# A change to a kernel

A Trainium2 kernel in raw Bass. Each change is traced through the code before it is run; then its result is given, and at the end why.

## The inputs

The reference program's inputs, by name, type and shape:

~~~text
L0_attn_hidden_states: float32 [8, 512, 512]
L0_attn_w_qkv: float32 [1536, 512]
L0_attn_w_o: float32 [512, 512]
L0_ffn_gate_W_packed: int32 [4096, 256]
L0_ffn_gate_scales: float32 [4096, 16]
L0_ffn_up_W_packed: int32 [4096, 256]
L0_ffn_up_scales: float32 [4096, 16]
L0_ffn_down_W_packed: int32 [512, 2048]
L0_ffn_down_scales: float32 [512, 128]
~~~

## The kernel

This version passes the check below. Parts that the changes do not touch are left out, as marked.

~~~python
import concourse.bass as bass
from concourse import mybir
F32 = mybir.dt.float32
F32R = mybir.dt.float32r
I32 = mybir.dt.int32
F16 = mybir.dt.float16
ALU = mybir.AluOpType
ACT = mybir.ActivationFunctionType
P = 128
BATCH, SEQ, HID = 8, 512, 512
HEADS = 16
HD = HID // HEADS
# ... lines 13 to 15 left out
KC = HID // P
TT = SEQ // P
GROUPS = HEADS // 4
TOK = BATCH * SEQ
MASKED = -1e30
PCOL = [0, 128, 384, 768]
TCOL = [0, 512, 896, 1280]
# ... lines 23 to 26 left out
class Plan:
    def __init__(self, nc):
        self.nc, self.at, self.where = nc, (nc.sbuf_base + 63) // 64 * 64, {}
    def __call__(self, name, shape, dtype, over=None, skip=0):
# ... lines 31 to 33 left out
        offset = self.where[over] + skip if over else self.at
        if not over:
            self.at += (size + 31) // 32 * 32
        self.where[name] = offset
        return self.nc.alloc_sbuf_tensor_at(name, shape, dtype, offset=offset)
def wait_apart(eng, passed, semaphore, value):
    eng.wait_ge(semaphore, value)
    eng.sem_inc(passed, 1)
def f32(ap):
    return ap.bitcast(F32)
def attention_phase(nc, bank, xT_dram, x_dram, wqkvT, woT, tri, ident_dram, x1_dram, x1T_dram, qk_dram):
    plan = Plan(nc)
    w_h = plan("w_h", [P, KC, 3 * HID], F32R)
    w_l = plan("w_l", [P, KC, 3 * HID], F32R)
    wo_h = plan("wo_h", [P, KC, HID], F32R)
    wo_l = plan("wo_l", [P, KC, HID], F32R)
    x_h = plan("x_h", [P, KC, SEQ], F32R)
    x_l = plan("x_l", [P, KC, SEQ], F32R)
    xs = plan("xs", [P, 2, SEQ], F32)
    qk_stage = plan("qk_stage", [P, 2, SEQ], F32)
    q_st = plan("q_st", [P, 2, 4, SEQ], F32R)
    k_st = plan("k_st", [P, 2, 4, SEQ], F32R)
    v_pad = plan("v_pad", [P, TT, HEADS, P], F32R)
    probs = plan("probs", [P, 4, PW], F32)
    w_stage = plan("w_stage", [P, 2, 4 * HID], F32, over="probs")
    pT_h = plan("pT_h", [P, TW], F32R)
    pT_l = plan("pT_l", [P, TW], F32R)
    lo_part = plan("lo_part", [64, SEQ], F32)
    a_sum = plan("a_sum", [P, SEQ], F32)
    a_h = plan("a_h", [P, KC, SEQ], F32R)
    a_l = plan("a_l", [P, KC, SEQ], F32R)
    y = plan("y", [P, TT, HID], F32)
    x1_stage = plan("x1_stage", [P, 2, 2, SEQ], F32)
    mask = plan("mask", [P, SEQ], F32)
    ident = plan("ident", [P, P], F32)
    neg_max = plan("neg_max", [P, 4, TT], F32)
    row_sum = plan("row_sum", [P, 4, TT], F32)
    row_inv = plan("row_inv", [P, 4, TT], F32)
    stats = plan("stats", [P, TT, 6], F32)
    mean_var = plan("mean_var", [P, TT, 2], F32)
    var_eps = plan("var_eps", [P, TT], F32)
    neg_half = plan("neg_half", [P, TT], F32)
    newton = plan("newton", [P, TT], F32)
    rstd = plan("rstd", [P, TT], F32)
    assert plan.at <= nc.sbuf_usable_end, plan.at
    proj_bank, s_bank, t_bank, o_bank = bank[0:2], bank[2:4], bank[4:6], bank[6:8]
    sem = lambda name: nc.alloc_semaphore("a_" + name)
# ... lines 81 to 85 left out
    x_high, x_split = sem("x_high"), sem("x_split")
    proj_done, proj_high, proj_free = sem("proj_done"), sem("proj_high"), sem("proj_free")
    qk_written = sem("qk_written")
    stack_loaded = [sem("stack_loaded0"), sem("stack_loaded1")]
    s_done, s_masked = sem("s_done"), sem("s_masked")
    exp_done, inv_done, norm_done = sem("exp_done"), sem("inv_done"), sem("norm_done")
    t_done, t_high, t_free = sem("t_done"), sem("t_high"), sem("t_free")
    pv_done, o_low, o_free = sem("pv_done"), sem("o_low"), sem("o_free")
    a_high, a_split = sem("a_high"), sem("a_split")
    y_loaded, y_stat, y_agg = sem("y_loaded"), sem("y_stat"), sem("y_agg")
    var_done, pow_done, newton_step, x1_done = sem("var_done"), sem("pow_done"), sem("newton_step"), sem("x1_done")
# ... lines 97 to 103 stand in the diff
        return (b * HEADS - (lag - s), s - lag + HEADS) if prev else None
    def pair_in(b, s, cur, prev):
        if s % 2:
            return None
        if s >= LAG_PAIR:
# ... lines 109 to 130 stand in the diff
                placed.setdefault(s, []).append((kind, n, use, high))
# ... lines 132 to 137 stand in the diff
    def use_base(b, cur, prev):
        if not prev:
            return PRE
# ... lines 141 to 153 stand in the diff
        with eng.Fori(1, BATCH - 1) as b:
            body(b, True, True, True)
        body(BATCH - 1, True, True, False)
        body(BATCH, False, True, False)
    SLOTS = HEADS
    block = nc.Block()
    with block as block:
        @block.sync
        def _(sp):
            def load_x(b, c):
                if c >= 2:
                    sp.wait_ge(x_split, b * KC + (c - 1))
                sp.dma_start(xs[:, c % 2, :], xT_dram[c * P:(c + 1) * P, bass.ts(b, SEQ)]).then_inc(x_loaded[c % 2], 16)
# ... lines 167 to 173 stand in the diff
                        part = j % 2 if which == 0 else j // 2
                        src = qk_dram[c % 2, which][:, part, :].rearrange("(g p) t -> p g t", g=4)
                        sp.dma_start(f32(dst[32 * j:32 * j + 32, c % 2, :, :]), src).then_inc(stack_loaded[c % 2], 16)
            load_x(0, 0)
            load_x(0, 1)
            for c in range(KC):
                if c >= 2:
                    sp.wait_ge(w_split, 2 * (c - 1))
                sp.dma_start(w_stage[:, c % 2, 0:3 * HID], wqkvT[c * P:(c + 1) * P, :]).then_inc(w_loaded[c % 2], 16)
                sp.dma_start(w_stage[:, c % 2, 3 * HID:], woT[c * P:(c + 1) * P, :]).then_inc(w_loaded[c % 2], 16)
            load_x(0, 2)
            load_x(0, 3)
            sp.dma_start(mask[:], tri).then_inc(const_loaded, 16)
            sp.dma_start(ident[:], ident_dram).then_inc(const_loaded, 16)
# ... lines 188 to 194 stand in the diff
                    for kind, c, use, _ in todo.get(s, []):
                        if kind in "qk":
# ... lines 197 to 212 stand in the diff
                    for t in X1T_SLOTS.get(s, ()):
                        if prev:
                            wait_apart(sp, passed, t_free, x1T_use(b, t, cur) + 3)
                            tok = (b - 1) * SEQ + t * P
                            for part in range(2):
# ... lines 218 to 224 stand in the diff
                        sp.dma_start(y[:], x_dram[bass.ts(b, SEQ), :].rearrange("(t p) h -> p t h", p=P)).then_inc(y_loaded, 16)
            batches(sp, body)
            sp.wait_ge(x1_stored, BATCH * 16)
            for stored in x1T_stored:
# ... lines 229 to 255 stand in the diff
                g, st = s % 4, s // 4 % 2
                n = max(P * (k + 1), FULL_RATE)
                pe.matmul(s_bank[k % 2][:, 0:n], q_st[:, st, g, k * P:(k + 1) * P], k_st[:, st, g, 0:n],
                          start=True, stop=True).then_inc(s_done, 1)
            def transpose_probs(use, count, h, k):
                if k == 0:
                    pe.wait_ge(norm_done, count * TT + TT)
                pe.wait_ge(t_free, use + 1)
                for i in range(k, TT):
                    last = pe.transpose(t_bank[k % 2][:, (i - k) * P:(i - k + 1) * P],
                                        probs[:, h % 4, PCOL[i] + k * P:PCOL[i] + (k + 1) * P], ident[:])
                last.then_inc(t_done, 1)
            def values(use, h, k):
                pe.wait_ge(t_free, use + 3)
                n = max(SEQ - k * P, FULL_RATE)
                out = o_bank[h // 2 % 2][:, SEQ - n:SEQ]
                col = TCOL[k] + SEQ - k * P - n
                pe.matmul(out, v_pad[:, k, h, :], pT_h[:, col:col + n],
                          start=(h % 2 == 0 and k == 0), stop=False, skip_group_check=True)
                pe.matmul(out, v_pad[:, k, h, :], pT_l[:, col:col + n],
                          start=False, stop=(h % 2 == 1 and k == TT - 1), skip_group_check=True).then_inc(pv_done, 1)
            def transpose_x1(use, t):
                pe.wait_ge(t_free, use + 1)
                for c in range(KC):
                    first = c // 2 * 256 + c % 2
                    last = pe.transpose(t_bank[t % 2][:, c * P:(c + 1) * P], y[:, t, first:first + 255:2], ident[:])
                last.then_inc(t_done, 1)
# ... lines 283 to 290 stand in the diff
                for s in range(SLOTS):
                    if cur and s % 4 == 0:
                        c = s // 4
                        pe.wait_ge(stack_loaded[c % 2], b * 256 + (c // 2 + 1) * 128)
# ... lines 295 to 305 stand in the diff
                                    pe.wait_ge(o_free, b * 8 + ((s - LAG_PV) // 2 + 1))
                                else:
                                    pe.wait_ge(o_free, b * 8 - ((LAG_PV - s) // 2 - 1))
                            use = (t_use(b, s - 1, k, cur, prev) if s else
                                   t_use(b - 1, SLOTS - 1, k, True, not isinstance(b, int) or b > 1))
                            values(use, v_head[1], k)
                        if t_head:
                            transpose_probs(t_use(b, s, k, cur, prev), *t_head, k)
                    if s == 9 and prev:
                        pe.wait_ge(x1_done, b * TT)
# ... lines 316 to 327 stand in the diff
            def copy(out, in_):
                return act.activation(out, in_, ACT.Copy)
            def x_part(b, c):
                act.wait_ge(x_loaded[c % 2], b * 32 + (c // 2 * 16 + 16))
                copy(x_h[:, c, :], xs[:, c % 2, :]).then_inc(x_high, 1)
            def project_high(nth, parity, kind, n, sent):
                act.wait_ge(proj_done, nth + 1)
                if kind in "qk":
                    act.wait_ge(qk_written, sent * 16)
                    copy(qk_stage[:, 0, :].bitcast(F32R), proj_bank[parity][:, :]).then_inc(proj_high, 1)
                else:
                    first = HEADS // 2 if kind == "v_second" else 0
                    v = proj_bank[parity][:, 0:HID // 2].rearrange("p (g e d) -> p e g d", e=2, d=HD)
                    dst = v_pad[:, n, first:first + HEADS // 2, :].rearrange("p (g e) n -> p e g n", e=2)
                    copy(dst[:, 0, :, 0:HD], v[:, 0, :, :])
                    copy(dst[:, 1, :, HD:2 * HD], v[:, 1, :, :]).then_inc(proj_high, 1)
            x_part(0, 0)
            x_part(0, 1)
            for c in range(KC):
                act.wait_ge(w_loaded[c % 2], 32 * (c // 2 + 1))
                copy(w_h[:, c, :], w_stage[:, c % 2, 0:3 * HID]).then_inc(w_high, 1)
                copy(wo_h[:, c, :], w_stage[:, c % 2, 3 * HID:]).then_inc(w_high, 1)
            x_part(0, 2)
            x_part(0, 3)
            act.wait_ge(zeroed, 1)
            for i, (kind, c) in enumerate((("q", 0), ("k", 0), ("q", 1), ("k", 1))):
                project_high(2 * i, 0, kind, c, i)
                project_high(2 * i + 1, 1, "v_first", i, None)
            def body(b, cur, prev, nxt):
                base, todo = use_base(b, cur, prev), projections(cur, prev, nxt)
                sent = b * 8 + 4
                for s in range(SLOTS):
                    e_head, t_head = head_in(b, s, LAG_EXP, cur, prev), head_in(b, s, LAG_T, cur, prev)
                    v_head, pair = head_in(b, s, LAG_PV, cur, prev), pair_in(b, s, cur, prev)
                    for k in range(TT):
                        if e_head:
                            count, h = e_head
                            n = P * (k + 1)
                            act.wait_ge(s_masked, count * TT + (k + 3))
# ... lines 367 to 369 left out
                        if t_head:
                            n = SEQ - k * P
                            act.wait_ge(t_done, t_use(b, s, k, cur, prev) + 1)
                            if v_head:
                                act.wait_ge(pv_done, v_head[0] * TT + (k + 1))
                            copy(pT_h[:, TCOL[k]:TCOL[k] + n], t_bank[k % 2][:, 0:n]).then_inc(t_high, 1)
                        if k == 0 and pair:
                            count, p = pair
# ... lines 378 to 383 stand in the diff
                            act.wait_ge(x1T_stored[t % 2], b * 64 - (64 - t // 2 * 32 - STORED_CREDIT))
                            copy(x1_stage[:, t % 2, 0, :].bitcast(F32R), t_bank[t % 2][:, :]).then_inc(t_high, 1)
                    group = group_in(b, s, cur, prev)
                    if group:
# ... lines 388 to 407 stand in the diff
            def low(out, whole, high):
                return dve.tensor_tensor(out, whole, high, ALU.subtract)
            dve.sem_inc(proj_free, CREDIT)
            dve.sem_inc(t_free, CREDIT)
            dve.sem_inc(s_masked, CREDIT)
            dve.sem_inc(o_free, CREDIT)
            for n in x1T_stored:
                dve.sem_inc(n, STORED_CREDIT)
            dve.memset(neg_half[:], -0.5)
            def x_part(b, c):
                dve.wait_ge(x_high, b * KC + (c + 1))
                low(x_l[:, c, :], xs[:, c % 2, :], f32(x_h[:, c, :])).then_inc(x_split, 1)
            x_part(0, 0)
            x_part(0, 1)
            for c in range(KC):
                dve.wait_ge(w_high, 2 * c + 1)
                low(w_l[:, c, :], w_stage[:, c % 2, 0:3 * HID], f32(w_h[:, c, :])).then_inc(w_split, 1)
                dve.wait_ge(w_high, 2 * c + 2)
                low(wo_l[:, c, :], w_stage[:, c % 2, 3 * HID:], f32(wo_h[:, c, :])).then_inc(w_split, 1)
            x_part(0, 2)
            x_part(0, 3)
            def project_low(high, parity, kind, n):
                dve.wait_ge(proj_high, high + 1)
                if kind in "qk":
                    low(qk_stage[:, 1, :].bitcast(F32R), proj_bank[parity][:, :], qk_stage[:, 0, :]).then_inc(proj_free, 1)
                else:
                    first = HEADS // 2 if kind == "v_second" else 0
                    v = proj_bank[parity][:, 0:HID // 2].rearrange("p (g e d) -> p e g d", e=2, d=HD)
                    dst = v_pad[:, n, first:first + HEADS // 2, :].rearrange("p (g e) n -> p e g n", e=2)
                    low(dst[:, 0, :, 64:64 + HD], v[:, 0, :, :], f32(dst[:, 0, :, 0:HD]))
                    low(dst[:, 1, :, 64 + HD:P], v[:, 1, :, :], f32(dst[:, 1, :, HD:2 * HD])).then_inc(proj_free, 1)
            for i, (kind, c) in enumerate((("q", 0), ("k", 0), ("q", 1), ("k", 1))):
                project_low(2 * i, 0, kind, c)
                project_low(2 * i + 1, 1, "v_first", i)
            dve.wait_ge(const_loaded, 32)
            def add_residual(b, use, parity, t):
                if t == 0:
                    dve.wait_ge(y_loaded, b * 16)
                dve.wait_ge(proj_done, use + 1)
                dve.tensor_tensor(y[:, t, :], proj_bank[parity][:, :], y[:, t, :], ALU.add).then_inc(proj_free, 1)
                dve.wait_ge(proj_free, use + 3)
                dve.bn_stats(stats[:, t, :], y[:, t, :]).then_inc(y_stat, 1)
                wait_apart(dve, passed, y_stat, b * TT - (TT - 1 - t))
                dve.bn_aggr(mean_var[:, t, :], stats[:, t, :]).then_inc(y_agg, 1)
            def body(b, cur, prev, nxt):
                base, todo = use_base(b, cur, prev), projections(cur, prev, nxt)
                for s in range(SLOTS):
                    n_head, t_head = head_in(b, s, LAG_NORM, cur, prev), head_in(b, s, LAG_T, cur, prev)
                    pair, group = pair_in(b, s, cur, prev), group_in(b, s, cur, prev)
                    if n_head:
                        count, h = n_head
                        dve.wait_ge(exp_done, count * TT + TT)
                        dve.reciprocal(row_inv[:, h % 4, :], row_sum[:, h % 4, :]).then_inc(inv_done, 1)
                    for k in range(TT):
                        if cur:
                            n = P * (k + 1)
                            if k == 0 and (s >= 4 or prev):
                                before = (t_use(b, s - 1, TT, cur, prev) if s else
                                          t_use(b - 1, SLOTS - 1, TT, True, not isinstance(b, int) or b > 1))
                                dve.wait_ge(t_done, before)
                            wait_apart(dve, passed, s_done, (b * HEADS + s) * TT + (k + 1))
                            dve.tensor_tensor_reduce(
                                probs[:, s % 4, PCOL[k]:PCOL[k] + n], s_bank[k % 2][:, 0:n], mask[:, SEQ - n:SEQ],
                                -SCALE, 3.0e38, ALU.add, ALU.min, neg_max[:, s % 4, k:k + 1]).then_inc(s_masked, 1)
                        if t_head:
                            n = SEQ - k * P
                            dve.wait_ge(t_high, t_use(b, s, k, cur, prev) + 1)
                            low(pT_l[:, TCOL[k]:TCOL[k] + n], t_bank[k % 2][:, 0:n],
                                f32(pT_h[:, TCOL[k]:TCOL[k] + n])).then_inc(t_free, 1)
                        if k == 0 and pair:
                            count, p = pair
                            dve.wait_ge(o_low, count + 1)
                            if p % 2 == 0 and (p or prev):
                                dve.wait_ge(a_high, (b * GROUPS + p // 2) if s >= LAG_PAIR else (b * GROUPS - (GROUPS - p // 2)))
# ... lines 482 to 487 stand in the diff
                            low(x1_stage[:, t % 2, 1, :].bitcast(F32R), t_bank[t % 2][:, :],
                                x1_stage[:, t % 2, 0, :]).then_inc(t_free, 1)
                    if group:
# ... lines 491 to 507 stand in the diff
                        dve.scalar_tensor_tensor(newton[:, :], newton[:, :], -0.5, rstd[:, :], ALU.mult,
                                                 ALU.mult).then_inc(newton_step, 1)
                        dve.wait_ge(newton_step, b * 3 - 1)
                        dve.scalar_tensor_tensor(rstd[:, :], newton[:, :], 1.5, rstd[:, :], ALU.add,
                                                 ALU.mult).then_inc(newton_step, 1)
                        dve.wait_ge(newton_step, b * 3)
                        for t in range(TT):
                            dve.tensor_scalar(y[:, t, :], y[:, t, :], mean_var[:, t, 0:1], rstd[:, t:t + 1],
                                              ALU.subtract, ALU.mult).then_inc(x1_done, 1)
            batches(dve, body)
        @block.gpsimd
        def _(pool):
            pool.memset(f32(pT_h[:]), 0.0)
            pool.memset(f32(pT_l[:]), 0.0)
            pool.memset(f32(v_pad[:]), 0.0).then_inc(zeroed, 1)
# ... lines 523 to 528 stand in the diff
                        for k in range(TT):
# ... lines 530 to 538 stand in the diff
NS = TOK // SUPER
ST = SUPER // TILE
SUB = TILE // P
GW = 256
NG = MLP // GW
STEPS = NG * ST
UNITS = 3
BLOCK = 32
C1, C2 = 0.7978845608028654, 0.044715
def feed_forward_phase(nc, bank, x1_dram, x1T_dram, packed, scales, out_dram):
    plan = Plan(nc)
    x_h = plan("bx_h", [P, KC, SUPER], F32R)
    x_l = plan("bx_l", [P, KC, SUPER], F32R)
    acc = plan("acc", [P, SUPER // P, HID], F32)
    wg = [plan(f"wg_{n}", [P, 2, KC, GW], F32R) for n in "hl"]
    wu = [plan(f"wu_{n}", [P, 2, KC, GW], F32R) for n in "hl"]
    wd = [plan(f"wd_{n}", [P, 2, 2, HID], F32R) for n in "hl"]
# ... lines 556 to 564 left out
    var_eps = plan("bvar_eps", [P, SUPER // P], F32)
    std = plan("bstd", [P, SUPER // P], F32)
    rstd = plan("brstd", [P, SUPER // P], F32)
    neg_mean = plan("neg_mean", [P, SUPER // P], F32)
    assert plan.at <= nc.sbuf_usable_end, plan.at
    g_bank, u_bank, d_bank = bank[0:2], bank[2:4], bank[4:8]
    sem = lambda name: nc.alloc_semaphore("b_" + name)
# ... lines 572 to 582 left out
    var_done, std_done, rstd_done = sem("var_done"), sem("std_done"), sem("rstd_done")
    out_made = sem("out_made")
    passed = sem("passed")
# ... lines 586 to 603 left out
    def weight_part(part, u, w, n):
        if u == 2:
            return wd[part][:, w, n, :]
        return (wg, wu)[u][part][:, w, n:KC:2, :]
# ... lines 608 to 610 left out
    with block as block:
        @block.sync
        def _(sp):
            def load_x(st, t):
                sp.wait_ge(u_done, st * (2 * STEPS) + (2 * t + 2))
                for part, dst in enumerate((x_h, x_l)):
                    src = x1T_dram[part].rearrange("(c p) t -> p c t", p=P)[:, :, bass.ds(st * SUPER + t * TILE, TILE)]
                    sp.dma_start(f32(dst[:, :, t * TILE:(t + 1) * TILE]), src).then_inc(x_loaded[t], 16)
            def load_acc(st, t):
                sp.wait_ge(out_stored[t], st * 16 + OUT_CREDIT)
                src = x1_dram[bass.ds(st * SUPER + t * TILE, TILE), :].rearrange("(a p) h -> p a h", p=P)
                sp.dma_start(acc[:, t * SUB:(t + 1) * SUB, :], src).then_inc(acc_loaded[t], 16)
            def load_unit(number, group, u, parity):
                sp.wait_ge(w_made, number * 2 + 2)
                loaded = unit_loaded[parity]
                if u < 2:
                    cols = bass.ts(group, GW)
                    sp.dma_start(half(codes[:, parity, :], u),
                                 packed[u][:, cols].rearrange("(c p) n -> p c n", p=P)).then_inc(loaded, 16)
                    for c in range(2):
                        src = scales[u][c * 8:(c + 1) * 8, cols].unsqueeze(1).broadcast_to([8, 16, GW])
                        sp.dma_start(scale[:, parity, c * GW:(c + 1) * GW], src).then_inc(loaded, 16)
                else:
                    sp.dma_start(codes[:, parity, :], packed[2][bass.ts(group, P), :]).then_inc(loaded, 16)
                    src = scales[2][bass.ts(group, 8), :].unsqueeze(1).broadcast_to([8, 16, HID])
                    sp.dma_start(scale[:, parity, :], src).then_inc(loaded, 32)
            for u in range(UNITS):
                load_unit(u, 0, u, u % 2)
            def body(st, group, pairs, all_steps, j, first):
                if first and j == 0:
                    for t in range(ST):
                        load_x(st, t)
# ... lines 643 to 646 left out
            def tail(st):
                for t in range(ST):
                    sp.wait_ge(out_made, st * (SUPER // P) + (t + 1) * SUB)
                    dst = out_dram[bass.ds(st * SUPER + t * TILE, TILE), :].rearrange("(a p) h -> p a h", p=P)
                    sp.dma_start(dst, acc[:, t * SUB:(t + 1) * SUB, :]).then_inc(out_stored[t], 16)
            steps(sp, tail, body)
            for t in range(ST):
                sp.wait_ge(out_stored[t], NS * 16 + OUT_CREDIT)
        @block.tensor
        def _(pe):
            def three(out, a, b, c, count, at, bt):
                pe.matmul(out, at(a[0]), bt(b[0]), start=(c == 0), stop=False)
                pe.matmul(out, at(a[0]), bt(b[1]), start=False, stop=False)
                return pe.matmul(out, at(a[1]), bt(b[0]), start=False, stop=(c == count - 1))
            def gate_up(step, w, t):
                for m in range(2):
                    pe.wait_ge(hid_done, step * 2 + (m + 1))
                    for weights, out, done in ((wg, g_bank[m], g_done), (wu, u_bank[m], u_done)):
                        for c in range(KC):
                            last = three(out[:, :], weights, (x_h, x_l), c, KC,
                                         lambda x: x[:, w, c, m * P:(m + 1) * P],
                                         lambda x: x[:, c, t * TILE:(t + 1) * TILE])
                        last.then_inc(done, 1)
            def down(step, w, parity):
                pe.wait_ge(inter_split, step * 2 + (2 + SPLIT_CREDIT))
                for q in range(SUB):
                    pe.wait_ge(d_added, step * SUB + (q + 1))
                    for m in range(2):
                        last = three(d_bank[q][:, :], inter, wd, m, 2,
                                     lambda x: x[:, parity, m, q * P:(q + 1) * P],
                                     lambda x: x[:, w, m, :])
                    last.then_inc(d_done, 1)
            def body(st, group, pairs, all_steps, j, first):
                g, t = j // ST, j % ST
                if first and g == 0:
# ... lines 682 to 685 left out
                if not (first and j == 0):
# ... lines 687 to 693 left out
        def _(act):
# ... lines 695 to 700 left out
            def body(st, group, pairs, all_steps, j, first):
                for m in range(2):
                    use = (all_steps + j) * 2 + m
                    h = hid[:, m, :]
                    act.wait_ge(g_done, use + 1)
                    act.wait_ge(inter_split, use + 1)
                    act.activation(h, g_bank[m][:, :], ACT.Square, scale=C2 ** 0.5).then_inc(square_done, 1)
                    act.wait_ge(poly_done, use + 1)
# ... lines 709 to 711 left out
                    act.wait_ge(hid_done, use + (1 + HID_CREDIT))
# ... lines 713 to 718 left out
            def tail(st):
                act.wait_ge(var_done, st + 1)
                act.activation(std[:, :], var_eps[:, :], ACT.Sqrt).then_inc(std_done, 1)
            steps(act, tail, body)
        @block.vector
        def _(dve):
# ... lines 725 to 733 left out
            def unpack(number, loads, u, parity):
                step = number * 5
                dve.wait_ge(unit_loaded[parity], loads * 48)
                dve.wait_ge(w_made, number * 2 + W_CREDIT)
                raw = codes[:, parity, :]
# ... lines 739 to 752 left out
                for n in range(2):
                    dve.wait_ge(w_split, number * 2 + (n + 1))
                    dve.scalar_tensor_tensor(w32[:, n, :], value[:, n, :], 2.0 ** 14, scale[:, parity, :],
# ... lines 756 to 762 left out
            def body(st, group, pairs, all_steps, j, first):
                for m in range(2):
                    use = (all_steps + j) * 2 + m
                    h = hid[:, m, :]
                    dve.wait_ge(square_done, use + 1)
                    dve.scalar_tensor_tensor(h, h, 1.0, g_bank[m][:, :], ALU.add, ALU.mult).then_inc(poly_done, 1)
                    for q in (2 * m, 2 * m + 1):
                        if not (first and j < 2):
                            if first and j < 6 and q == 0:
                                dve.wait_ge(acc_loaded[j - 2], st * 16 + 16)
                            add_down(all_steps + (j - 2), (j - 2) % ST, q)
                    dve.wait_ge(tanh_done, use + 1)
                    dve.scalar_tensor_tensor(h, h, 1.0, g_bank[m][:, :], ALU.add, ALU.mult).then_inc(gelu_done, 1)
                    dve.wait_ge(u_done, use + (1 + U_CREDIT))
                    dve.wait_ge(gelu_done, use + 1)
# ... lines 778 to 782 left out
            def tail(st):
# ... lines 784 to 790 left out
                for a in range(n):
                    wait_apart(dve, passed, stat_done, st * n + (a + 1))
                    dve.bn_aggr(mean_var[:, a, :], stats[:, a, :]).then_inc(agg_done, 1)
                dve.wait_ge(agg_done, st * n + n)
                dve.tensor_scalar(var_eps[:, :], mean_var[:, :, 1], EPS, None, ALU.add).then_inc(var_done, 1)
                dve.tensor_scalar(neg_mean[:, :], mean_var[:, :, 0], -1.0, None, ALU.mult)
                dve.wait_ge(std_done, st + 1)
                dve.reciprocal(rstd[:, :], std[:, :]).then_inc(rstd_done, 1)
            steps(dve, tail, body)
        @block.gpsimd
        def _(pool):
            def weight_low(number, u, w):
                for n in range(2):
                    pool.wait_ge(w_high, number * 2 + (n + 1))
                    pool.tensor_tensor(weight_part(1, u, w, n), half(w32[:, n, :], u),
                                       f32(weight_part(0, u, w, n)), ALU.subtract).then_inc(w_split, 1)
            for u in range(UNITS):
                weight_low(u, u, 0)
            def body(st, group, pairs, all_steps, j, first):
                for m in range(2):
                    pool.wait_ge(inter_high, (all_steps + j) * 2 + (m + 1))
                    pool.tensor_tensor(inter[1][:, j % 2, m, :], hid[:, m, :],
                                       f32(inter[0][:, j % 2, m, :]), ALU.subtract).then_inc(inter_split, 1)
# ... lines 814 to 816 left out
            def tail(st):
                wait_apart(pool, passed, rstd_done, st + 1)
                for a in range(SUPER // P):
                    pool.tensor_scalar(acc[:, a, :], acc[:, a, :], neg_mean[:, a:a + 1], rstd[:, a:a + 1],
                                       ALU.add, ALU.mult).then_inc(out_made, 1)
            steps(pool, tail, body)
def program(nc, a, out):
    def internal(name, shape):
        return nc.dram_tensor(name, shape, F32, kind="Internal").ap()
    x1_dram = internal("x1_scratch", [TOK, HID])
    x1T_dram = internal("x1T_scratch", [2, HID, TOK])
    qk_dram = internal("qk_scratch", [2, 2, P, 2, SEQ])
    bank = [nc.alloc_psum_tensor(f"bank{i}", [P, 512], F32) for i in range(8)]
# ... lines 830 to 833 left out
def kernel(L0_attn_hidden_states, L0_attn_w_qkv, L0_attn_w_o, L0_ffn_gate_W_packed, L0_ffn_gate_scales,
# ... lines 835 to 841 left out
    x = np.ascontiguousarray(np.asarray(L0_attn_hidden_states).reshape(TOK, HID))
    causal = np.zeros((P, SEQ), np.float32)
    causal[:, SEQ - P:][np.triu_indices(P, 1)] = MASKED
# ... lines 845 to 860 left out
    out = nc.dram_tensor("out", [TOK, HID], F32, kind="ExternalOutput").ap()
    program(nc, aps, out)
    result = run_bass_kernel_spmd(nc, [arrays], core_ids=[0])
    return result.results[0]["out"].reshape(BATCH, SEQ, HID)
~~~

## The check

Each version is built for the chip and then run in the instruction-level simulator with its race detector on. The run must end, and the outputs must be finite and agree with the reference within bounds. A version can fail by a data race, a semaphore race, a deadlock, NaN or inf, wrong values, a read of memory that it has not written, or a refusal by the build. The simulator fills memory that was never written with NaN and refuses most reads of bytes that still belong to an earlier tile.

## Change 1, to the kernel above

~~~diff
--- before.py
+++ after.py
@@ -97,7 +97,7 @@
     x1_stored = sem("x1_stored")
     x1T_stored = [sem("x1T_stored0"), sem("x1T_stored1")]
     passed = sem("passed")
-    LAG_EXP, LAG_NORM, LAG_T, LAG_PV, LAG_PAIR = 1, 2, 3, 4, 6
+    LAG_EXP, LAG_NORM, LAG_T, LAG_PV, LAG_PAIR, LAG_SPLIT = 1, 2, 3, 4, 6, 9
     def head_in(b, s, lag, cur, prev):
         if s >= lag:
             return (b * HEADS + (s - lag), s - lag) if cur and s - lag < HEADS else None
@@ -109,22 +109,24 @@
             return (b * 8 + (s - LAG_PAIR) // 2, (s - LAG_PAIR) // 2) if cur else None
         return (b * 8 - (LAG_PAIR - s) // 2, 8 - (LAG_PAIR - s) // 2) if prev else None
     def group_in(b, s, cur, prev):
-        if s % 4:
+        if s % 4 != 1:
             return None
-        if s >= 8:
-            return (b * GROUPS + (s - 8) // 4, (s - 8) // 4) if cur else None
-        return (b * GROUPS - (8 - s) // 4, GROUPS - (8 - s) // 4) if prev else None
+        if s >= LAG_SPLIT:
+            return (b * GROUPS + (s - LAG_SPLIT) // 4, (s - LAG_SPLIT) // 4) if cur else None
+        return (b * GROUPS - (LAG_SPLIT - s) // 4, GROUPS - (LAG_SPLIT - s) // 4) if prev else None
+    OUT_SLOT = 6
+    NEXT_SLOT = OUT_SLOT + TT
     def projections(cur, prev, nxt):
         plan_ = {}
         if cur:
             plan_ = {0: [("q", 2)], 1: [("k", 2)], 2: [("q", 3)], 3: [("k", 3)],
-                     4: [("v_second", 0), ("v_second", 1)], 5: [("v_second", 2)], 6: [("v_second", 3)]}
+                     4: [("v_second", 0), ("v_second", 1)], 5: [("v_second", 2), ("v_second", 3)]}
         if prev:
-            for s, t in ((5, 0), (6, 1), (7, 2), (7, 3)):
-                plan_.setdefault(s, []).append(("out", t))
+            for t in range(TT):
+                plan_[OUT_SLOT + t] = [("out", t)]
         if nxt:
-            for i, (kind, c) in enumerate((("q", 0), ("k", 0), ("q", 1), ("k", 1))):
-                plan_[12 + i] = [(kind, c), ("v_first", i)]
+            plan_.update({10: [("q", 0)], 11: [("k", 0)], 12: [("q", 1)], 13: [("k", 1)],
+                          14: [("v_first", 0), ("v_first", 1)], 15: [("v_first", 2), ("v_first", 3)]})
         placed, use, high = {}, 0, 0
         for s in sorted(plan_):
             for kind, n in plan_[s]:
@@ -132,6 +134,8 @@
                 use += 1
                 high += kind != "out"
         return placed
+    def split_after(todo, s, k):
+        return [work for i, work in enumerate(todo.get(s, ())) if (i + 1) * TT // len(todo[s]) == k + 1]
     def uses_before(slot, cur, prev, nxt):
         return sum(len(v) for s, v in projections(cur, prev, nxt).items() if s < slot)
     PRE = 8
@@ -141,13 +145,14 @@
         return b * 20 + 4 if cur else BATCH * 20 + 4 - 8
     def high_base(b):
         return b * 16 + PRE
-    X1T_SLOTS = {9: (0, 1), 10: (2, 3)}
+    NORM_SLOT = 10
+    X1T_SLOTS = {11: (0, 1), 12: (2, 3)}
     def t_use(b, s, k, cur, prev):
         if not prev:
             return (s - LAG_T) * TT + k
-        return b * 68 - 16 + s * TT + k + (4 if s > 10 else 2 if s > 9 else 0)
+        return b * 68 - 16 + s * TT + k + (4 if s > 12 else 2 if s > 11 else 0)
     def x1T_use(b, t, cur):
-        return b * 68 - 16 + ((40, 41, 46, 47)[t] if cur else 12 + t)
+        return b * 68 - 16 + ((48, 49, 54, 55)[t] if cur else 12 + t)
     CREDIT = 2
     def batches(eng, body):
         body(0, True, False, True)
@@ -167,7 +172,7 @@
             def write_qk(use, which, c):
                 sp.wait_ge(proj_free, use + 3)
                 sp.dma_start(qk_dram[c % 2, which], qk_stage[:]).then_inc(qk_written, 16)
-            def read_stacks(n, c, written):
+            def read_stacks(c, written):
                 wait_apart(sp, passed, qk_written, written * 16)
                 for which, dst in enumerate((q_st, k_st)):
                     for j in range(4):
@@ -188,7 +193,7 @@
             for i, (kind, c) in enumerate((("q", 0), ("k", 0), ("q", 1), ("k", 1))):
                 write_qk(2 * i, "qk".index(kind), c)
                 if kind == "k":
-                    read_stacks(1, c, 2 * c + 2)
+                    read_stacks(c, 2 * c + 2)
             def body(b, cur, prev, nxt):
                 base, todo = use_base(b, cur, prev), projections(cur, prev, nxt)
                 for s in range(SLOTS):
@@ -197,16 +202,13 @@
                             if kind == "q":
                                 wait_apart(sp, passed, stack_loaded[c % 2], b * 256 + (128 if c >= 2 else 256))
                             write_qk(base + use, "qk".index(kind), c)
-                    if s in (3, 7) and cur:
+                    if s % 4 == 3 and (cur if s < 8 else nxt):
                         wait_apart(sp, passed, s_done, (b * HEADS + s + 1) * TT)
-                        read_stacks(None, s // 4 + 2, b * 8 + (6 if s == 3 else 8))
-                    if s in (13, 15) and nxt:
-                        wait_apart(sp, passed, s_done, (b * HEADS + (12 if s == 13 else 16)) * TT)
-                        read_stacks(None, (s - 13) // 2, b * 8 + (10 if s == 13 else 12))
-                    if s == 8 and nxt:
-                        for k in range(KC):
-                            load_x(b + 1, k)
-                    if s == 9 and prev:
+                        read_stacks((s // 4 + 2) % 4, b * 8 + (6 + s // 4 * 2))
+                    if OUT_SLOT <= s + 1 < NEXT_SLOT and nxt:
+                        for c in (0, 1) if s + 1 == OUT_SLOT else (s + 2 - OUT_SLOT,) if s + 2 < NEXT_SLOT else ():
+                            load_x(b + 1, c)
+                    if s == NORM_SLOT + 1 and prev:
                         wait_apart(sp, passed, x1_done, b * TT)
                         sp.dma_start(x1_dram[bass.ts(b - 1, SEQ), :].rearrange("(t p) h -> p t h", p=P),
                                      y[:]).then_inc(x1_stored, 16)
@@ -218,7 +220,7 @@
                                 sp.dma_start(
                                     x1T_dram[part].rearrange("(c p) t -> p c t", p=P)[:, :, bass.ds(tok, P)],
                                     x1_stage[:, t % 2, part, :].rearrange("p (c t) -> p c t", c=KC)).then_inc(x1T_stored[t % 2], 16)
-                    if s == 11 and cur:
+                    if s == 13 and cur:
                         if prev:
                             wait_apart(sp, passed, t_done, x1T_use(b, 3, cur) + 1)
                             wait_apart(sp, passed, x1_stored, b * 16)
@@ -229,27 +231,27 @@
                 sp.wait_ge(stored, BATCH * TT // 2 * 32 + STORED_CREDIT)
         @block.tensor
         def _(pe):
-            def three(out, ah, al, bh, bl, at, bt):
-                for c in range(KC):
-                    pe.matmul(out, at(ah, c), bt(bh, c), start=(c == 0), stop=False)
-                    pe.matmul(out, at(ah, c), bt(bl, c), start=False, stop=False)
-                    last = pe.matmul(out, at(al, c), bt(bh, c), start=False, stop=(c == KC - 1))
-                return last
-            def project(use, parity, kind, n):
-                pe.wait_ge(proj_free, use + 1)
-                out = proj_bank[parity]
+            def project(use, parity, kind, n, c):
+                if c == 0:
+                    pe.wait_ge(proj_free, use + 1)
                 if kind in "qk":
-                    col = "qk".index(kind) * HID + n * P
-                    last = three(out[:, :], w_h, w_l, x_h, x_l, lambda w, k: w[:, k, col:col + P],
-                                 lambda x, k: x[:, k, :])
+                    out, left, right = proj_bank[parity][:, :], (w_h, w_l), (x_h, x_l)
+                    cols = slice(0, SEQ)
+                    first = "qk".index(kind) * HID + n * P
+                    rows = slice(first, first + P)
                 elif kind == "out":
-                    last = three(out[:, :], a_h, a_l, wo_h, wo_l, lambda a, k: a[:, k, n * P:(n + 1) * P],
-                                 lambda w, k: w[:, k, :])
+                    out, left, right = proj_bank[parity][:, :], (a_h, a_l), (wo_h, wo_l)
+                    rows, cols = slice(n * P, (n + 1) * P), slice(0, HID)
                 else:
-                    col = 2 * HID + (HID // 2 if kind == "v_second" else 0)
-                    last = three(out[:, 0:HID // 2], x_h, x_l, w_h, w_l, lambda x, k: x[:, k, n * P:(n + 1) * P],
-                                 lambda w, k: w[:, k, col:col + HID // 2])
-                last.then_inc(proj_done, 1)
+                    out, left, right = proj_bank[parity][:, 0:HID // 2], (x_h, x_l), (w_h, w_l)
+                    first = 2 * HID + (HID // 2 if kind == "v_second" else 0)
+                    rows, cols = slice(n * P, (n + 1) * P), slice(first, first + HID // 2)
+                passes = ((0, 0), (0, 1), (1, 0))
+                for i, (l, r) in enumerate(passes):
+                    last = pe.matmul(out, left[l][:, c, rows], right[r][:, c, cols],
+                                     start=(c == 0 and i == 0), stop=(c == KC - 1 and i == 2))
+                if c == KC - 1:
+                    last.then_inc(proj_done, 1)
             def scores(b, s, k):
                 use = (b * HEADS + s) * TT + k
                 pe.wait_ge(s_masked, use + 1)
@@ -283,8 +285,10 @@
             pe.wait_ge(w_split, 2 * KC)
             pe.wait_ge(x_split, KC)
             for i, (kind, c) in enumerate((("q", 0), ("k", 0), ("q", 1), ("k", 1))):
-                project(2 * i, 0, kind, c)
-                project(2 * i + 1, 1, "v_first", i)
+                for j in range(KC):
+                    project(2 * i, 0, kind, c, j)
+                for j in range(KC):
+                    project(2 * i + 1, 1, "v_first", i, j)
             pe.wait_ge(const_loaded, 32)
             def body(b, cur, prev, nxt):
                 base, todo = use_base(b, cur, prev), projections(cur, prev, nxt)
@@ -295,11 +299,18 @@
                     if cur and s == 4:
                         pe.wait_ge(proj_free, base + 2)
                     if cur and s == 12:
-                        pe.wait_ge(proj_free, base + uses_before(8, cur, prev, nxt) + 2)
+                        pe.wait_ge(proj_free, base + uses_before(OUT_SLOT, cur, prev, nxt) + 2)
+                    if s == OUT_SLOT and prev:
+                        pe.wait_ge(a_split, b * GROUPS)
+                    if s == NEXT_SLOT and nxt:
+                        pe.wait_ge(x_split, b * KC + 2 * KC)
+                    pieces = [(kind, n, use, c) for kind, n, use, _ in todo.get(s, []) for c in range(KC)]
                     t_head, v_head = head_in(b, s, LAG_T, cur, prev), head_in(b, s, LAG_PV, cur, prev)
                     for k in range(TT):
                         if cur:
                             scores(b, s, k)
+                        for kind, n, use, c in pieces[k * len(pieces) // TT:(k + 1) * len(pieces) // TT]:
+                            project(base + use, use % 2, kind, n, c)
                         if v_head:
                             if v_head[1] % 2 == 0 and k == 0:
                                 if s >= LAG_PV:
@@ -316,12 +327,6 @@
                     for t in X1T_SLOTS.get(s, ()):
                         if prev:
                             transpose_x1(x1T_use(b, t, cur), t)
-                    if s == 12 and nxt:
-                        pe.wait_ge(x_split, b * KC + 2 * KC)
-                    if s == 5 and prev:
-                        pe.wait_ge(a_split, b * GROUPS)
-                    for kind, n, use, _ in todo.get(s, []):
-                        project(base + use, use % 2, kind, n)
             batches(pe, body)
         @block.scalar
         def _(act):
@@ -378,6 +383,18 @@
                             act.wait_ge(pv_done, count * (2 * TT) + 2 * TT)
                             act.wait_ge(o_free, count + 2)
                             copy(lo_part[:, :], o_bank[p % 2][64:P, :]).then_inc(o_low, 1)
+                        if k == 1 and OUT_SLOT <= s < NEXT_SLOT and nxt:
+                            if s == OUT_SLOT:
+                                act.wait_ge(proj_done, base + uses_before(OUT_SLOT, cur, prev, nxt))
+                            x_part(b + 1, s - OUT_SLOT)
+                        for kind, n, use, _ in split_after(todo, s, k):
+                            if kind == "v_second" and n == 0 and prev:
+                                act.wait_ge(pv_done, b * (HEADS * TT))
+                            if kind == "v_first" and n == 0:
+                                act.wait_ge(pv_done, (b * HEADS + 8) * TT)
+                            if kind != "out":
+                                project_high(base + use, use % 2, kind, n, sent)
+                                sent = sent + (kind in "qk")
                     for t in X1T_SLOTS.get(s, ()):
                         if prev:
                             act.wait_ge(t_done, x1T_use(b, t, cur) + 1)
@@ -388,20 +405,8 @@
                         count, c = group
                         act.wait_ge(o_free, count * 2 + 4)
                         if c == 0 and prev:
-                            act.wait_ge(proj_done, base + uses_before(8, cur, prev, nxt))
+                            act.wait_ge(proj_done, base + uses_before(NEXT_SLOT, cur, prev, nxt))
                         copy(a_h[:, c, :], a_sum[:, :]).then_inc(a_high, 1)
-                    if s == 8 and nxt:
-                        act.wait_ge(proj_done, base + uses_before(8, cur, prev, nxt))
-                    if 8 <= s < 12 and nxt:
-                        x_part(b + 1, s - 8)
-                    if s == 4 and cur and prev:
-                        act.wait_ge(pv_done, b * (HEADS * TT))
-                    if s == 12 and nxt:
-                        act.wait_ge(pv_done, (b * HEADS + 8) * TT)
-                    for kind, n, use, _ in todo.get(s, []):
-                        if kind != "out":
-                            project_high(base + use, use % 2, kind, n, sent)
-                            sent = sent + (kind in "qk")
             batches(act, body)
         @block.vector
         def _(dve):
@@ -482,6 +487,11 @@
                             r = 64 * (p % 2)
                             dve.tensor_tensor(a_sum[r:r + 64, :], o_bank[p % 2][0:64, :], lo_part[:, :],
                                               ALU.add).then_inc(o_free, 1)
+                        for kind, n, use, high in split_after(todo, s, k):
+                            if kind == "out":
+                                add_residual(b, base + use, use % 2, n)
+                            else:
+                                project_low(high_base(b) + high, use % 2, kind, n)
                     for t in X1T_SLOTS.get(s, ()):
                         if prev:
                             dve.wait_ge(t_high, x1T_use(b, t, cur) + 1)
@@ -491,17 +501,10 @@
                         count, c = group
                         dve.wait_ge(a_high, count + 1)
                         low(a_l[:, c, :], a_sum[:, :], f32(a_h[:, c, :])).then_inc(a_split, 1)
-                    if 8 <= s < 12 and nxt:
-                        x_part(b + 1, s - 8)
-                    for kind, n, use, high in todo.get(s, []):
-                        if kind == "out":
-                            add_residual(b, base + use, use % 2, n)
-                        else:
-                            project_low(high_base(b) + high, use % 2, kind, n)
-                    if s == 7 and prev:
+                    if s == NEXT_SLOT - 1 and prev:
                         dve.wait_ge(y_agg, b * TT)
                         dve.tensor_scalar(var_eps[:, :], mean_var[:, :, 1], EPS, None, ALU.add).then_inc(var_done, 1)
-                    if s == 8 and prev:
+                    if s == NORM_SLOT and prev:
                         dve.wait_ge(pow_done, b)
                         dve.tensor_tensor(newton[:, :], var_eps[:, :], rstd[:, :], ALU.mult).then_inc(newton_step, 1)
                         dve.wait_ge(newton_step, b * 3 - 2)
@@ -523,6 +526,9 @@
             def body(b, cur, prev, nxt):
                 for s in range(SLOTS):
                     head = head_in(b, s, LAG_NORM, cur, prev)
+                    if s == NORM_SLOT and prev:
+                        pool.wait_ge(var_done, b)
+                        pool.tensor_tensor(rstd[:, :], var_eps[:, :], neg_half[:, :], ALU.pow).then_inc(pow_done, 1)
                     if head:
                         count, h = head
                         wait_apart(pool, passed, inv_done, count + 1)
@@ -530,9 +536,11 @@
                             p = probs[:, h % 4, PCOL[k]:PCOL[k] + P * (k + 1)]
                             pool.tensor_scalar(p, p, row_inv[:, h % 4, k:k + 1], 1.0, ALU.mult,
                                                ALU.mult).then_inc(norm_done, 1)
-                    if s == 8 and prev:
-                        pool.wait_ge(var_done, b)
-                        pool.tensor_tensor(rstd[:, :], var_eps[:, :], neg_half[:, :], ALU.pow).then_inc(pow_done, 1)
+                    if OUT_SLOT <= s < NEXT_SLOT and nxt:
+                        c = s - OUT_SLOT
+                        pool.wait_ge(x_high, (b + 1) * KC + (c + 1))
+                        pool.tensor_tensor(x_l[:, c, :], xs[:, c % 2, :], f32(x_h[:, c, :]),
+                                           ALU.subtract).then_inc(x_split, 1)
             batches(pool, body)
 TILE = 512
 SUPER = 2048
~~~

### Trace

**Step 1, hunks in order.**
- Plan helpers: adds `LAG_SPLIT = 9`, and `group_in` now fires at slots 1, 5, 9, 13. `projections` moves: q/k 2 and 3 at slots 0 to 3, v_second at 4 and 5, out at 6 to 9, next q/k at 10 to 13, v_first at 14 and 15.
- `split_after` places each drain at a step k.
- `NORM_SLOT = 10`, `X1T_SLOTS` 11 and 12, and new numbers in `t_use` and `x1T_use`.
- Sync: `read_stacks` loses an argument and runs at slots 3, 7, 11, 15. `load_x` runs at slots 5 to 7, the x1 store at 11, and the y load at 13.
- Tensor: `project` does one c per call inside the k loop. The `a_split` and `x_split` waits move before the loop, and the v wait counts uses before slot 6.
- Scalar: x parts and projection drains move into the k loop.
- Vector: drains move into the loop, x parts for later batches are removed, variance moves to slot 9 and normalisation to slot 10.
- GpSimd: the power moves to the head of slot 10, and the x low part is added (`x_l`, `xs`, `x_split`).

**Step 2, plan arithmetic.** A full batch has 8 uses before slot 6, 4 outs, then 8 more: 20, the stride in `b * 20`. Batch 0 has 16 uses on PRE = 8, giving 24, and `1 * 20 + 4 = 24`. High counts are 16 per batch, matching `b * 16 + PRE`. `split_after` with one item gives 4 // 1 = 4, so k = 3; with two it gives 2 and 4, so k = 1 and 3. PE's `pieces` lists have 4 or 8 entries, so one or two run per k; with 8 the first item ends at k = 1, before the drain at k = 1. The numbers agree.

**Step 3, transpose numbering.** For b = 1, slot 11 uses offsets 44 to 47, x1T tiles 0 and 1 take 48 and 49, slot 12 adds 2 and takes 50 to 53, tiles 2 and 3 take 54 and 55, and slot 13 starts at 52 + 4 = 56. There is no gap or overlap, and t parity matches the bank (48 even, 49 odd).

**Step 4, x double buffer and the new GpSimd work.** Could `xs[:, 0]` be reloaded at slot 5 while an older reader remains? SP passed `write_qk` for q/k 2 and 3 of this batch, whose `proj_free` wait follows PE projections. Those follow PE's `x_split` wait on all four parts, so the GpSimd reads of `xs` are finished. At s = 6 c is 2 and at s = 7 c is 3; each waits `x_split` at `b * KC + (c - 1)` of the new batch, met by part c − 2.

Could `x_h` be overwritten under PE? `act.wait_ge(proj_done, base + uses_before(OUT_SLOT, ...))` holds until the last v_second matmul. GpSimd writes `x_l` after `x_high`, so the same wait covers it. The operands are SBUF only, which is legal on an engine that cannot touch PSUM.

`x_split` now has two producers, DVE for batch 0 and GpSimd later. GpSimd's first increment follows `x_high >= 5`, which follows a `proj_done` that PE reaches only after `x_split >= 4`. The phases do not mix.

**Step 5, stacks, v_pad and a.** `read_stacks` gets c = 2, 3, 0, 1 at slots 3, 7, 11, 15, with written counts 6, 8, 10, 12 over b * 8; the q/k writes at slots 0 to 3 and 10 to 13 supply those. Its `s_done` wait releases the old buffer.

v_first at slot 14 waits `(b * HEADS + 8) * TT` on `pv_done`, reached at slot 11. v_second at slot 4 waits `b * (HEADS * TT)`, finished at slot 3. Group c = 3 of the old batch falls at slot 5, and PE waits `a_split` at `b * GROUPS` before slot 6. Group 0 at slot 9 waits `proj_done` up to `uses_before(NEXT_SLOT)`, so PE has finished reading `a_h`; its slot 9 out projection is not behind any later ACT work.

**Step 6, who still waits on the normalisation.** `x1_done` is incremented only in the DVE block now headed `if s == NORM_SLOT and prev`, so at the end of slot 10, after that slot's k loop. It was slot 8 before. Its waiters are SP, moved to slot 11, and PE. On PE the printed lines, outside every hunk, remain:

`if s == 9 and prev:`
`    pe.wait_ge(x1_done, b * TT)`

They sit after the k loop of slot 9 and before the `X1T_SLOTS` loop. The hunk that removes PE's trailing waits begins at the `X1T_SLOTS` line just below, so this wait survives at slot 9. Does DVE reach its slot 10 end without PE's slot 10?

**Step 7, run b = 1 by hand.** Here cur and prev are both true. PE finishes its k loop in slot 9 and waits for `x1_done >= 4`. No credit for `x1_done` is among DVE's printed initial increments (`proj_free`, `t_free`, `s_masked`, `o_free`, `x1T_stored`), and batch 0 has prev false, so the count is 0.

DVE finishes slot 9, including `var_done` at 1, and enters slot 10. At k = 0 it takes `wait_apart(dve, passed, s_done, (b * HEADS + s) * TT + (k + 1))`, that is (16 + 10) * 4 + 1 = 105. PE has issued scores through slot 9 only: (16 + 10) * 4 = 104. Score 105 is issued in PE's slot 10, behind the `x1_done` wait.

GpSimd may do the power at the head of its slot 10 and raise `pow_done`, but that does not help: DVE consumes it only after the slot 10 loop. PE waits on DVE and DVE waits on PE. The PE stream is in order at its waits, and no other engine increments `x1_done` or `s_done`, so the cycle is closed on every schedule.

**Step 8, anything met earlier?** Batch 0 has prev false, so neither the wait nor the normalisation occurs, and it runs through. Steps 2 to 5 showed no unordered access in it. In batch 1, `add_residual` at slots 6 to 9 waits `y_loaded >= 16`, which SP issued at slot 13 of batch 0. Slot 9's out projection needs `proj_free`, which DVE gives in slot 7. Nothing stops earlier. The waits are runtime semaphores inside a `Fori`, so the stop would show in the simulator.

**Step 9, weighing.** The moves of buffers, stacks and GpSimd work hold on the printed lines. One wait stayed at slot 9 while its producer moved to the end of slot 10, and that gives a certain mutual wait in batch 1 at score 105. The forecast is a hang.

Verdict before the run: it deadlocks (chance of passing: 3 in 100).

### Result

The version failed with a data race.

~~~text
RaceCondition: Single-core race (core 0)
WRITE(a_sum_65) without proper synchronization with prior op READ(a_sum_65) which is DVE instruction #156, but this WRITE is only synchronized with DVE instructions through #152.
Prior Instruction I-5681 : DVE TensorTensor wait:S[a_a_high]>=1 out=[dt.float32r@a_l_67_set:[[2048, 128], [1, 512]]] in=[dt.float32@a_sum_65_set:[[512, 128], [1, 512]], dt.float32@a_h_66_set:[[2048, 128], [1, 512]]] op=AluOpType.subtract  update:S[a_a_split]++1
Current Instruction I-5692 : DVE TensorTensor wait:S[a_a_high]>=1 out=[dt.float32@a_sum_65_set:[[512, 64], [1, 512]]] in=[dt.float32@bank6_set:[[512, 64], [1, 512]], dt.float32@lo_part_64_set:[[512, 64], [1, 512]]] op=AluOpType.add  update:S[a_o_free]++1
~~~

## Trying a fix

The message names two Vector operations on `a_sum`: the subtraction that reads it into `a_l` (DVE #156, raising `a_split`), and the later pair addition that overwrites 64 rows, ordered only after DVE #152. `group_in` now puts group 0 at the end of slot 9, and `pair_in` puts pair 2 at k = 0 of slot 10; before, slot 9 lay between them. Score 41 needs only 39 masks, all earlier than the subtraction. The pair's `a_high >= 1` covers the Scalar copy, not the Vector read. The `group_in` move set this off. A repair must supply completion of the Vector read. The `a_split` wait does so with the same counts, and that read itself followed `a_high`, so replacing the semaphore keeps both orders. Steps 6 and 7 separately hold: `x1_done` needs its PE wait moved.

~~~diff
--- before.py
+++ after.py
@@ -323,5 +323,5 @@
                         if t_head:
                             transpose_probs(t_use(b, s, k, cur, prev), *t_head, k)
-                    if s == 9 and prev:
+                    if s == NORM_SLOT + 1 and prev:
                         pe.wait_ge(x1_done, b * TT)
                     for t in X1T_SLOTS.get(s, ()):
@@ -484,5 +484,5 @@
                             dve.wait_ge(o_low, count + 1)
                             if p % 2 == 0 and (p or prev):
-                                dve.wait_ge(a_high, (b * GROUPS + p // 2) if s >= LAG_PAIR else (b * GROUPS - (GROUPS - p // 2)))
+                                dve.wait_ge(a_split, (b * GROUPS + p // 2) if s >= LAG_PAIR else (b * GROUPS - (GROUPS - p // 2)))
                             r = 64 * (p % 2)
                             dve.tensor_tensor(a_sum[r:r + 64, :], o_bank[p % 2][0:64, :], lo_part[:, :],
~~~

Pairs 2, 4 and 6 follow groups 0, 1 and 2, and pair 0 of a later batch follows group 3; the `a_split` counts match in each case, and every awaited increment stands earlier in the Vector stream, so no new cycle arises. PE now waits for `x1_done` after slot 11's scores and before its first x1 transpose, while Vector supplies it at the end of slot 10. The remaining risk is a later race that the early stop hid, so passing is likely but not certain. Chance of passing: 77 in 100.

The patched version passed the check.

The run confirms that both hunks together satisfy the check; it tested neither alone, so the moved `x1_done` wait rests on the code, and the patched version was not run on a chip. The patch cures the reported race. It gives up only the freedom to start the pair's addition before the subtraction into `a_l` completes. Another place to mend is an added `a_split` wait just after the kept `a_high` wait.

## Why change 1 failed

The rule, from the message, is that DVE program order does not count: the overwrite needs a wait that proves the read of the same engine complete. Before the change, the waits of slot 10 proved slot 9 work that lay after the slot 8 split. The transpose waits lag like the score waits: use 28 needs `t_free >= 29`, with `CREDIT` of 2 the 27th `low` into `pT_l`, slot 9 k = 2.

On a chip harm looks unlikely, not run: three DVE compute instructions intervene, and the Trainium skill's VectorE page measures that one removes a stale read-after-write. The case here is a write after a read.

The trace in hindsight. Step 5 failed. It followed group 0 only into `a_h` ("PE has finished reading `a_h`") and never asked who overwrites its source, `a_sum`. Step 8 then declared of batch 0 that steps 2 to 5 "showed no unordered access in it", taking silence for a check. Counting the slot 10 waits against `CREDIT` would have shown where they end.

The mutual wait of steps 6 and 7 holds in the code. No run reached it, since the race came in batch 0, and the patched version does not have it, because its PE wait is at `NORM_SLOT + 1`. Step 9's "The moves of buffers, stacks and GpSimd work hold on the printed lines" was false for `a_sum`, so its forecast named a stop that lies behind the race.

To carry over. When a schedule change moves a read closer to the next overwrite of the same buffer on the same engine, check that some wait before the overwrite proves that read complete under this checker. A semaphore raised by another engine's read of the buffer does not when that engine's read comes first, as with `a_high` here, and credits make the remaining waits lag.
